# A change to a kernel

A Trainium2 kernel in raw Bass. Each change is traced through the code before it is run; then its result is given, and at the end why.

## The inputs

From the reference program:

~~~python
kernel_name = 'mk_xattn_ffn_d2_seqx_r8_2bdd24'
~~~

The reference program's inputs, by name, type and shape:

~~~text
x: float32 [4, 256, 256]
ctx_1024: float32 [4, 256, 128]
mask_BxS2_bf1: bool [4, 256]
L0_xattn_Wq: float32 [256, 2048]
L0_xattn_Wk: float32 [128, 1024]
L0_xattn_Wv: float32 [128, 1024]
L0_xattn_Wo: float32 [2048, 256]
L0_ffn_gate_w: float32 [8, 256]
L0_ffn_w_gate: float32 [8, 256, 176]
L0_ffn_w_up: float32 [8, 256, 176]
L0_ffn_w_down: float32 [8, 176, 256]
L0_ffn_shgate_w: float32 [256]
L0_ffn_shw_gate: float32 [256, 352]
L0_ffn_shw_up: float32 [256, 352]
L0_ffn_shw_down: float32 [352, 256]
L1_xattn_in_proj_w: float32 [256, 128]
L1_xattn_conv_w: float32 [256, 1, 4]
L1_xattn_conv_b: float32 [256]
L1_xattn_x_proj_w: float32 [40, 256]
L1_xattn_dt_proj_w: float32 [256, 8]
L1_xattn_dt_proj_b: float32 [256]
L1_xattn_A_log: float32 [256, 16]
L1_xattn_D: float32 [256]
L1_ffn_gate_w: float32 [256, 768]
L1_ffn_up_w: float32 [256, 768]
L1_ffn_down_w: float32 [768, 256]
L1_ffn_gate_scale: float32 [768]
L1_ffn_up_scale: float32 [768]
L1_ffn_down_scale: float32 [256]
~~~

## The kernel

This version passes the check below. Parts that the changes do not touch are left out, as marked.

~~~python
from contextlib import ExitStack
import concourse.bass as bass
from concourse import mybir
F32 = mybir.dt.float32
F32R = mybir.dt.float32r
U8 = mybir.dt.uint8
I32 = mybir.dt.int32
ALU = mybir.AluOpType
ACT = mybir.ActivationFunctionType
AX = mybir.AxisListType
P = 128
B, T, D = 4, 256, 256
C = 128
H, G = 16, 8
TT = T // P
DB = D // P
E, HE, HS = 8, 176, 352
J0 = -(-(E * HE + HS) // P)
HID1 = 768
J1 = HID1 // P
NS, RANK, TAPS = 16, 8, 4
ET = 2
PAIR = 2 * T
# ... lines 24 to 34 stand in the diff
         -0.13674769705383674, 0.07836166801762622, -0.02958850739253811, 0.005253457797007794]
SMALL = [
# ... lines 37 to 41 left out
SMALL_COLS = 0
for _name, _n in SMALL:
# ... lines 44 to 50 stand in the diff
ITEMS = ffn_items()
# ... lines 52 to 61 stand in the diff
            beside.setdefault((b - 1) * G - 5 + n, []).append(step)
# ... lines 63 to 72 stand in the diff
        if i < UNITS:
            steps.append(("S", i))
        if i + 1 < UNITS:
# ... lines 76 to 82 stand in the diff
            steps.append(("T", i - 2))
        if 3 <= i <= UNITS + 2:
# ... lines 85 to 87 left out
        if i >= 4:
            steps.append(("O", i - 4))
            if (i - 4) % G == G - 1:
                steps.append(("res", (i - 4) // G))
# ... lines 92 to 103 stand in the diff
            steps.append(("sum", v - 1))
        steps += beside.pop(i, [])
        if i == UNITS:
            steps.append(("comb", 0))
# ... lines 108 to 114 stand in the diff
    for m, (k, j) in enumerate(ITEMS):
# ... lines 116 to 125 stand in the diff
                v += 1
                steps += [("scanB", v)] if v < 2 * NS else []
                steps.append(("sum", v - 1))
# ... lines 129 to 141 stand in the diff
                a, b = 2 * p, 2 * p + 1
                tail = [[("stat", (2, a)), ("ynorm", a), ("stat", (2, b)), ("ymul", a), ("ynorm", b)],
# ... lines 144 to 150 left out
def build_program(nc, x, ctx_n, ctx_t, fold_w, ffn_w, small, expert_sel, mask, down_scale, out):
    stack = ExitStack()
    with stack:
        def sb(name, shape, dt=F32):
            return stack.enter_context(nc.sbuf_tensor(name, shape, dt))
        def sem(name):
            return stack.enter_context(nc.semaphore(name))
        xs = sb("xs", [P, B * TT, D])
        cn = [sb(f"cn_{s}", [P, B * TT, C], F32R) for s in ("hi", "lo")]
        ct = [sb(f"ct_{s}", [P, B * T], F32R) for s in ("hi", "lo")]
        stage = sb("stage", [P, 2560])
        stage_fold = stage[:, :].rearrange("p (s n) -> p s n", s=2)
        stage_ffn = stage[:, 0:3 * FFN_COLS].rearrange("p (s n) -> p s n", s=3)
        mw = [sb(f"mw_{s}", [P, G * 512], F32R) for s in ("hi", "lo")]
        nw = [sb(f"nw_{s}", [P, G * 512], F32R) for s in ("hi", "lo")]
        xnt = [sb(f"xnt_{s}", [P, DB, B * T], F32R) for s in ("hi", "lo")]
        qt = [sb(f"qt_{s}", [P, 2, 512], F32R) for s in ("hi", "lo")]
        prob = sb("prob", [P, 4, 512])
        probs = [prob[:, 0:2, :], prob[:, 2:4, :], stage[:, 1536:2560].rearrange("p (h n) -> p h n", h=2)]
        pt = [sb(f"pt_{s}", [P, TT, 2, T], F32R) for s in ("hi", "lo")]
        ot = [sb(f"ot_{s}", [P, 2, 512], F32R) for s in ("hi", "lo")]
        sm = sb("sm", [P, SMALL_COLS])
        mask_sb = sb("mask_sb", [P, B * T], U8)
        mask_bias = sb("mask_bias", [P, 2, T])
        mask_any = sb("mask_any", [P, B])
        dscale = sb("dscale", [P, D])
        s_min = sb("s_min", [P, 3, 4])
        dhalf = sb("dhalf", [P, ET])
        neg_ident = sb("neg_ident", [P, P], F32R)
# ... lines 180 to 187 left out
        xc = front[:, 0:2, :]
# ... lines 189 to 191 left out
        dtt = sb("dtt", [P, ET, 512])
        dtu = sb("dtu", [P, ET, 512])
        ys = sb("ys", [P, ET, B * T])
        bc = sb("bc", [P, 512], F32R)
        sel = sb("sel", [P, NS, P], F32R)
        ring = sb("ring", [P, 4, 512])
        acoef = sb("acoef", [P, ET, NS])
        lg = sb("lg", [P, 4, 10])
        ex = sb("ex", [P, 4, 10])
# ... lines 201 to 206 stand in the diff
        rw = [sb(f"rw_{s}", [P, DB * 10], F32R) for s in ("hi", "lo")]
        ucoef = sb("ucoef", [P, J1])
        gcoef = sb("gcoef", [P, J1])
        ysb = mask_bias
        in_split = [sb(f"in_split_{s}", [P, ET * P], F32R)[:, :] for s in ("hi", "lo")]
        q1c = cmp_[:, :]
        bank = [stack.enter_context(nc.psum_tensor(f"bank{i}", [P, 512], F32)) for i in range(8)]
        misc = bank[7]
        def small_(name):
            a, b = SMALL_AT[name]
            return sm[:, a:b]
        ident = small_("ident")
        in_w, xp_w = small_("in_w"), small_("xp_w")
        dt_w = small_("dt_w")[0:RANK, :]
        conv_w, conv_b, dt_b, d_skip = (small_(n) for n in ("conv_w", "conv_b", "dt_b", "d_skip"))
# ... lines 222 to 225 left out
        esel = nw[0][0:64, 0:J0 * P]
        combt = [nw[0][0:64, J0 * P:J0 * P + 512], nw[1][0:64, 0:512]]
        HID_AT = J0 * P + 512
# ... lines 229 to 241 stand in the diff
        xn_ready, xt_hi = sem("xn_ready"), sem("xt_hi")
        q_filled, q_hi, q_lo = sem("q_filled"), sem("q_hi"), sem("q_lo")
        s_filled, s_masked, q_left = sem("s_filled"), sem("s_masked"), sem("q_left")
        p_exp, p_inv, p_norm = sem("p_exp"), sem("p_inv"), sem("p_norm")
        t_filled, t_hi, t_lo = sem("t_filled"), sem("t_hi"), sem("t_lo")
        v_filled, o_hi, o_lo, o_summed = (sem(n) for n in ("v_filled", "o_hi", "o_lo", "o_summed"))
        res_done = sem("res_done")
        mbias_ready = sem("mbias_ready")
        pre_tanh, pre_u, pre_bc_hi, pre_dtl, pre_na, pre_e, dt_ready, dtu_ready = (
            sem(n) for n in ("pre_tanh", "pre_u", "pre_bc_hi", "pre_dtl", "pre_na", "pre_e", "dt_ready", "dtu_ready"))
        a_exp, sel_ready = sem("a_exp"), sem("sel_ready")
        b_ready, da_ready, dbu_ready, scanned, hc_ready, y_added = (
            sem(n) for n in ("b_ready", "da_ready", "dbu_ready", "scanned", "hc_ready", "y_added"))
        yg_norm, yg_tanh, yg_ready = sem("yg_norm"), sem("yg_tanh"), sem("yg_ready")
        lg_ready, lg_exp, cm_ready, ct_hi = (sem(n) for n in ("lg_ready", "lg_exp", "cm_ready", "ct_hi"))
        w_hi, w_lo = sem("w_hi"), sem("w_lo")
        q1_scale, q1_round, w1_ready = sem("q1_scale"), sem("q1_round"), sem("w1_ready")
        g_filled, u_filled, c_filled = sem("g_filled"), sem("u_filled"), sem("c_filled")
        h_tanh, h_g, h_u, h_c, h_hi, h_lo = (sem(n) for n in ("h_tanh", "h_g", "h_u", "h_c", "h_hi", "h_lo"))
# ... lines 261 to 272 stand in the diff
        ffn_slot = {key: (n % 3, n // 3 + 1) for n, key in enumerate(ffn_loads)}
        block = stack.enter_context(nc.Block())
# ... lines 275 to 286 stand in the diff
            for g in range(2, G):
                sp.wait_ge(n_filled, g - 1)
                sp.dma_start(stage_fold[:, g % 2, :], fold_w[g]).then_inc(fold_in[g % 2], 16)
            for n, (kind, a) in enumerate(ffn_loads):
                if n == 0:
                    sp.wait_ge(n_filled, G)
# ... lines 293 to 305 left out
        def _(pe):
            def three(bank_ap, a, b, start, stop, skip=False):
                terms = [(a[0], b[0])]
                if b[1] is not None:
                    terms.append((a[0], b[1]))
                if a[1] is not None:
                    terms.append((a[1], b[0]))
                for n, (l, r) in enumerate(terms):
                    last = nc.tensor.matmul(bank_ap, l, r, start=start and n == 0, stop=stop and n == len(terms) - 1,
                                            skip_group_check=skip)
                return last
            def take_misc(key):
                if use[key]:
                    pe.wait_ge(misc_done, use[key])
            def fold(g):
                pe.wait_ge(fold_in[g % 2], 16 * (g // 2 + 1))
                wq = stage_fold[:, g % 2, 0:512]
# ... lines 323 to 338 stand in the diff
                    pe.wait_ge(small_in, 16)
                pe.wait_ge(xn_ready, ln_no[arg] + 1)
# ... lines 341 to 345 left out
                last.then_inc(misc_filled, 1)
            def conv(arg):
                p, e = arg
# ... lines 349 to 371 stand in the diff
                nc.tensor.matmul(misc[:, :], sel[64:128, v % NS, :], bc[64:128, :], start=True, stop=True).then_inc(misc_filled, 1)
            def q_part(u):
                b, g = divmod(u, G)
                pe.wait_ge(misc_done, use[("ln", (0, b))] + 1)
# ... lines 376 to 379 left out
                for h in range(2):
                    for d in range(DB):
                        at = g * 512 + (h * DB + d) * P
                        last = three(bank[1][:, h * T:(h + 1) * T], [w[:, at:at + P] for w in mw],
                                     [w[:, d, b * T:(b + 1) * T] for w in xnt], h == 0 and d == 0, d == DB - 1, skip=True)
# ... lines 385 to 390 stand in the diff
                b, g = divmod(u, G)
                pe.wait_ge(q_lo, u + 1)
# ... lines 393 to 400 left out
            def t_part(u):
                pe.wait_ge(p_norm, u + 1)
                for h in range(2):
# ... lines 404 to 407 left out
                    for t in range(TT):
                        for s in range(TT):
                            last = nc.tensor.transpose(bank[4 + h][:, s * T + t * P:s * T + (t + 1) * P],
                                                       probs[u % 3][:, h, t * T + s * P:t * T + (s + 1) * P], ident)
                    last.then_inc(t_filled, 1)
# ... lines 413 to 418 stand in the diff
                    last = three(bank[6][:, :], [w[:, b * TT + s, :] for w in cn],
                                 [w[:, s, :, :].rearrange("p h t -> p (h t)") for w in pt], s == 0, s == TT - 1)
                last.then_inc(v_filled, 1)
            def o_part(u):
# ... lines 423 to 426 left out
                for t in range(TT):
                    for h in range(2):
                        last = three(bank[0][:, t * D:(t + 1) * D],
                                     [w[:, u % 2, h * T + t * P:h * T + (t + 1) * P] for w in ot],
# ... lines 431 to 444 stand in the diff
                pe.wait_ge(cm_ready, p + 1)
                for t in range(4):
                    last = nc.tensor.transpose(misc[0:64, t * P:(t + 1) * P], cm[:, t, :], ident)
                last.then_inc(misc_filled, 1)
            def g_part(m):
# ... lines 450 to 500 left out
            def yt(b):
                take_misc(("yt", b))
                pe.wait_ge(yg_ready, b + 1)
                for t in range(TT):
# ... lines 505 to 512 stand in the diff
        @block.scalar
        def _(act):
            def copy(dst, src, scale=1.0):
                return nc.scalar.activation(dst, src, ACT.Copy, scale=scale)
# ... lines 517 to 535 stand in the diff
                    act.wait_ge(q_filled, G * (b + 1))
# ... lines 537 to 539 left out
                copy(xnt[0][:, :, b * T:(b + 1) * T], misc[:, :].rearrange("p (d t) -> p d t", d=DB)).then_inc(xt_hi, 1)
            def link(ins):
                chain[0] += 1
# ... lines 543 to 562 stand in the diff
                nc.scalar.activation(xc[:, :, :], xc[:, :, :], ACT.Relu).then_inc(pre_e, 1)
            def scan_b(v):
# ... lines 565 to 577 left out
            def q_part(u):
# ... lines 579 to 585 left out
            def e_part(u):
# ... lines 587 to 594 left out
            def t_part(u):
                for h in range(2):
# ... lines 597 to 599 left out
                    copy(pt[0][:, :, h, :], bank[4 + h][:, :].rearrange("p (s t) -> p s t", s=TT)).then_inc(t_hi, 1)
            def v_part(u):
                act.wait_ge(v_filled, u + 1)
# ... lines 603 to 608 stand in the diff
            def comb(p):
# ... lines 610 to 615 left out
            def w_part(m):
                slot, times = ffn_slot[("W", m)]
# ... lines 618 to 623 left out
            def g_part(m):
# ... lines 625 to 637 left out
                copy(hid[0][m % 3], prob[:, m % 4, :]).then_inc(h_hi, 1)
            def ynorm(b):
                act.wait_ge(yg_norm, b + 1)
# ... lines 641 to 648 stand in the diff
        @block.vector
        def _(dve):
            v_ = nc.vector
            chain = [0]
            def link(ins):
                chain[0] += 1
                ins.then_inc(v_chain, 1)
                dve.wait_ge(v_chain, chain[0])
            def misc_ready(key):
# ... lines 658 to 684 stand in the diff
                    dve.wait_ge(x_in, 16 if b == 0 else 32)
                for t in range(TT):
                    last = v_.bn_stats(bn[:, t, :], xs[:, b * TT + t, :])
                link(last)
                for t in range(TT):
                    last = v_.bn_aggr(mv[:, t, :], bn[:, t, :])
                link(last)
                v_.tensor_scalar(rstd[:, :].unsqueeze(2), mv[:, :, 1:2], EPS, None, ALU.add).then_inc(mv_ready, 1)
            def normalise(arg):
                kind, b = arg
# ... lines 695 to 702 left out
            def norm(arg):
                normalise(arg).then_inc(xn_ready, 1)
                xn_use[0] = use[("ln", arg)] + 1
            def ln(arg):
                kind, b = arg
                dve.wait_ge(xt_hi, ln_no[arg] + 1)
                at = slice(b * T, (b + 1) * T)
                v_.tensor_tensor(xnt[1][:, :, at], misc[:, :].rearrange("p (d t) -> p d t", d=DB),
                                 xnt[0][:, :, at].bitcast(F32), ALU.subtract).then_inc(misc_done, 1)
            def conv(arg):
                p, e = arg
                misc_ready(("in", p, e))
                if p and e == 0:
                    dve.wait_ge(scanned, 2 * NS)
                    dve.wait_ge(dbu_ready, 2 * NS)
                w = conv_w[:, e * TAPS:(e + 1) * TAPS]
                link(v_.tensor_scalar(xc[:, e, :], misc[:, :], w[:, TAPS - 1:TAPS], conv_b[:, e:e + 1], ALU.mult, ALU.add))
                for back in range(1, TAPS):
                    o = xc[:, e, :].rearrange("p (b l) -> p b l", b=2)[:, :, back:T]
                    i = misc[:, :].rearrange("p (b l) -> p b l", b=2)[:, :, 0:T - back]
                    last = v_.scalar_tensor_tensor(o, i, w[:, TAPS - 1 - back:TAPS - back], o, ALU.mult, ALU.add)
# ... lines 724 to 732 stand in the diff
                                                   ALU.mult, ALU.subtract)
                last.then_inc(misc_done, 1)
            def softplus(arg):
# ... lines 736 to 745 stand in the diff
                    v_.memset(da.rearrange("p e (b l) -> p (e b) l", b=2)[:, :, 0:1], 0.0).then_inc(dtu_ready, 1)
            def scan_c(v):
# ... lines 748 to 754 left out
                for e in range(ET):
# ... lines 756 to 758 left out
                    v_.tensor_tensor(s, s, misc[:, :], ALU.mult).then_inc(hc_ready if e == 0 else misc_done, 1)
            def q_part(u):
                b, g = divmod(u, G)
# ... lines 762 to 767 stand in the diff
                b, g = divmod(u, G)
                if g == 0:
                    dve.wait_ge(mbias_ready, b + 1)
                for h in range(2):
                    dve.wait_ge(s_filled, 2 * u + h + 1)
                    if u >= 3 and h == 0:
                        dve.wait_ge(t_filled, 2 * (u - 2))
                    if u == 2 and h == 0:
                        dve.wait_ge(n_filled, G)
                    if u == 0 and h == 0:
                        dve.wait_ge(ctx_lo, 1)
                    for t in range(TT):
                        i = 2 * h + t
                        last = v_.tensor_tensor_reduce(
                            out=probs[u % 3][:, h, t * T:(t + 1) * T], in0=bank[2 + h][:, t * T:(t + 1) * T],
# ... lines 783 to 785 left out
            def t_part(u):
# ... lines 787 to 790 left out
            def i_part(u):
# ... lines 792 to 795 left out
            def v_part(u):
                dve.wait_ge(o_hi, u + 1)
                v_.tensor_tensor(ot[1][:, u % 2, :], bank[6][:, :], ot[0][:, u % 2, :].bitcast(F32), ALU.subtract).then_inc(o_lo, 1)
            def res(b):
# ... lines 800 to 835 left out
            def g_part(m):
# ... lines 837 to 847 left out
                else:
                    v_.tensor_scalar(t, t, ucoef[:, j:j + 1], None, ALU.mult).then_inc(h_c, 1)
            def w1_part(j):
                slot, times = ffn_slot[("W1", j)]
                dve.wait_ge(ffn_in[slot], 16 * times)
                w = stage_ffn[:, slot, :]
# ... lines 854 to 859 stand in the diff
                    dve.wait_ge(o_summed, UNITS)
                v_.tensor_tensor(w1slot[j], q1c[:, :], w, ALU.add).then_inc(w1_ready, 1)
                dve.wait_ge(w1_ready, j + 1)
            def acc(k):
                p = k % 2
                dve.wait_ge(d_done, LAST[k] + 1)
                for n, bk in enumerate(acc_banks(k)):
                    rows = xs[:, p * 4 + 2 * n:p * 4 + 2 * n + 2, :]
# ... lines 868 to 881 left out
            def ynorm(b):
# ... lines 883 to 890 left out
            def yt(b):
                misc_ready(("yt", b))
# ... lines 893 to 900 stand in the diff
                    do[kind](a)
# ... lines 902 to 907 stand in the diff
                gp.tensor_tensor(s, s, s_inv[:, u % 3, :].unsqueeze(2).to_broadcast([P, 4, T]), ALU.mult).then_inc(p_norm, 1)
# ... lines 909 to 913 left out
            def add(v, e):
# ... lines 915 to 924 left out
            def scan_b(v):
                pool.wait_ge(misc_done, use[("B", v)] + 1)
                if v % NS == 0:
                    pool.wait_ge(dtu_ready, v // NS + 1)
                for e in range(ET):
                    product(v, e)
# ... lines 931 to 937 stand in the diff
            pool.wait_ge(g_const, 1)
            def rstd_part(arg):
                pool.wait_ge(mv_ready, stat_no[arg] + 1)
                gp.tensor_tensor(rstd[:, :], rstd[:, :], neg_half[:, :], ALU.pow).then_inc(rstd_ready, 1)
            def w_part(m):
                slot, times = ffn_slot[("W", m)]
                pool.wait_ge(w_hi, m + 1)
                gp.tensor_tensor(wslot[1][m % WSLOTS], stage_ffn[:, slot, :], wslot[0][m % WSLOTS].bitcast(F32), ALU.subtract).then_inc(w_lo, 1)
# ... lines 946 to 955 stand in the diff
           L0_ffn_w_up, L0_ffn_w_down, L0_ffn_shgate_w, L0_ffn_shw_gate, L0_ffn_shw_up, L0_ffn_shw_down,
# ... lines 957 to 966 left out
    ctx = np.ascontiguousarray(ctx_1024).reshape(B * T, C)
    wq = np.asarray(L0_xattn_Wq).reshape(D, G, 2, P)
    wk = np.asarray(L0_xattn_Wk).reshape(C, G, P)
    wv = np.asarray(L0_xattn_Wv).reshape(C, G, P)
    wo = np.asarray(L0_xattn_Wo).reshape(G, 2, P, D)
    fold_w = np.concatenate([
        wq.transpose(1, 3, 2, 0).reshape(G, P, 2 * D), wo.transpose(0, 2, 1, 3).reshape(G, P, 2 * D),
        wk.transpose(1, 2, 0), wv.transpose(1, 2, 0)], axis=2)
# ... lines 975 to 984 left out
    xp = np.asarray(L1_xattn_x_proj_w)
    xp_t = np.zeros((ET * P, P), f32)
    for at in (0, 32):
        xp_t[:, at:at + RANK + NS] = xp[:RANK + NS].T
    for at in (64, 96):
        xp_t[:, at + RANK:at + RANK + NS] = xp[RANK + NS:].T
    dt_w = np.zeros((P, ET * P), f32)
# ... lines 992 to 995 left out
    lower = np.broadcast_to((np.arange(E)[None, :] < np.arange(E)[:, None]).astype(f32).reshape(1, E * E), (P, E * E))
    sel = np.zeros((P, NS), f32)
    for at in (0, 32, 64, 96):
# ... lines 999 to 1009 left out
    small = np.concatenate([parts[n] for n, _ in SMALL], axis=1)
# ... lines 1011 to 1017 left out
    for name, a in arrays.items():
        given[f"in_{name}"] = a = np.ascontiguousarray(a)
        args.append(nc.dram_tensor(f"in_{name}", a.shape, mybir.dt.from_np(a.dtype), kind="ExternalInput").ap())
# ... lines 1021 to 1024 left out
~~~

## The check

Each version is built for the chip and then run in the instruction-level simulator with its race detector on. The run must end, and the outputs must be finite and agree with the reference within bounds. A version can fail by a data race, a semaphore race, a deadlock, NaN or inf, wrong values, a read of memory that it has not written, or a refusal by the build. The simulator fills memory that was never written with NaN and refuses most reads of bytes that still belong to an earlier tile.

## Change 1, to the kernel above

~~~diff
--- before.py
+++ after.py
@@ -24,11 +24,11 @@
 UNITS = B * G
 FOLD_COLS = 2 * 2 * D + 2 * C
 FFN_COLS = 2 * DB * P + D
-START = (0, 0, 0, 0, 1)
-SOFT = 4
+START = (0, 0, 0, 0, 0, 1, 1, 1)
+SOFT = 5
 WSLOTS = 5
-W_AT = ((0, 29), (1, 30), (2, 31), (3, 32), (4, 33))
-ATT_SCANS = 28
+W_AT = ((0, 30), (1, 31), (2, 32), (3, 33), (4, 34))
+ATT_SCANS = 20
 EPS = 1e-5
 MASKED = 1e30
 LOG1P = [0.9999999705406568, -0.49999501516786626, 0.3331927134249427, -0.2484436989243044, 0.19111431080478863,
@@ -44,7 +44,7 @@
     SMALL_AT[_name] = (SMALL_COLS, SMALL_COLS + _n)
     SMALL_COLS += _n
 def ffn_items():
-    order = START + (1, 0) * (J0 - 1 - START.count(0)) + (0,)
+    order = START + (0, 1) * (J0 - 2 - START.count(0)) + (0, 0)
     order += (1,) * (J0 - order.count(1))
     items = [(k, order[:m].count(k)) for m, k in enumerate(order)]
     return items + [(k, j) for k in (2, 3) for j in range(J1)]
@@ -52,10 +52,24 @@
 LAST = [max(m for m, (k, _) in enumerate(ITEMS) if k == phase) for phase in range(4)]
 def timeline():
     norm = lambda kind, b: [("stat", (kind, b)), ("norm", (kind, b)), ("ln", (kind, b))]
-    steps = [("ctx", 0)] + norm(0, 0) + [
-        ("conv", (0, 0)), ("conv", (0, 1)), ("fold", 0), ("fold", 1), ("dt", 0), ("fold", 2), ("fold", 3),
-        ("soft", (0, 0)), ("soft", (0, 1)), ("fold", 4), ("fold", 5), ("soft", (0, 2)), ("fold", 6), ("soft", (0, 3)), ("fold", 7)]
-    steps += norm(0, 1) + [("scanB", 0), ("Q", 0), ("R", 0)]
+    prep_steps = lambda p: [
+        [("conv", (p, 0))], [("silu", (p, 0)), ("conv", (p, 1))], [("silu", (p, 1))], [("xp", p)],
+        [("dt", (p, 0)), ("dt", (p, 1))], [("abs", p), ("soft", (p, 0))]] + [[("soft", (p, n))] for n in range(1, SOFT)]
+    first = prep_steps(0)
+    steps = [("stat", (0, 0)), ("ctx", 0), ("norm", (0, 0)), ("fold", 0), ("setup", 0), ("ln", (0, 0)), ("fold", 1)]
+    for g in range(2, G + 2):
+        steps += first.pop(0)
+        steps += [("fold", g)] if g < G else []
+        if g == 5:
+            steps += [("stat", (0, 1))]
+        if g == 6:
+            steps += [("norm", (0, 1))]
+        if g == 7:
+            steps += [("ln", (0, 1))]
+    steps += [("Q", 0), ("R", 0)]
+    for more in first:
+        steps += more
+    steps += [("scanB", 0)]
     beside = {}
     for b in (2, 3):
         for n, step in enumerate(norm(0, b)):
@@ -63,10 +77,12 @@
     for b in (0, 1, 2):
         for n, step in enumerate(norm(1, b)):
             beside.setdefault((b + 1) * G + 5 + n, []).append(step)
-    beside.setdefault(24, []).append(("gate", 0))
+    beside.setdefault(24, []).append(("rows", 0))
+    beside.setdefault(25, []).append(("gate", 0))
+    beside.setdefault(31, []).append(("esel", 0))
     for j, i in W_AT:
         beside.setdefault(i, []).append(("W", j))
-    v, scans, prep, pause = 0, ATT_SCANS, [], 0
+    v, prep = 0, []
     for i in range(UNITS + 4):
         if i + 1 < UNITS:
             steps.append(("Q", i + 1))
@@ -76,7 +92,7 @@
             steps.append(("R", i + 1))
         if i < UNITS:
             steps.append(("E", i))
-        now = v < scans and (i - pause) * scans >= v * UNITS and not prep
+        now = v < ATT_SCANS and not prep
         if now:
             steps.append(("scanC", v))
         if 2 <= i <= UNITS + 1:
@@ -92,12 +108,12 @@
         if now:
             v += 1
             if v == NS:
-                prep = [("conv", (1, 0)), ("conv", (1, 1)), ("dt", 1)] + [("soft", (1, n)) for n in range(SOFT)] + [("scanB", v)]
+                prep = prep_steps(1)
+                prep[-1].append(("scanB", v))
             else:
                 steps.append(("scanB", v))
         elif prep:
-            steps.append(prep.pop(0))
-            pause += 1
+            steps += prep.pop(0)
         if i < UNITS:
             steps.append(("N", i))
         if now:
@@ -108,7 +124,8 @@
         if i > UNITS + 1:
             steps.append(("G", i - UNITS - 2))
     steps.append(("stat", (1, 3)))
-    steps += prep
+    for more in prep:
+        steps += more
     assert not beside, beside
     wq = 0
     tail = []
@@ -116,10 +133,6 @@
         now = m > 2 and v < 2 * NS and m % 2 == 0
         if now:
             steps.append(("scanC", v))
-        if m == 3:
-            steps += [("ln", (1, 3)), ("gate", 1)]
-        if m == 4:
-            steps += [("comb", 1)]
         if m >= 2:
             steps.append(("G", m))
             if now:
@@ -129,13 +142,12 @@
             steps.append(("D", m - 2))
             if ITEMS[m - 2][0] == 1 and ITEMS[m - 2][1] + WSLOTS < J0:
                 steps.append(("W", ITEMS[m - 2][1] + WSLOTS))
-            if m == 2:
-                steps += [("norm", (1, 3))]
+            steps += {2: [("norm", (1, 3))], 3: [("ln", (1, 3)), ("rows", 1)], 4: [("gate", 1), ("comb", 1)]}.get(m, [])
         for q in range(3):
             if m == LAST[q] + 2:
                 steps.append(("acc", q))
-        if m >= 7 and m % 3 == 1 and wq < J1:
-            steps.append(("W1", wq))
+        if m >= 5 and m % 2 and wq < 2 * J1:
+            steps.append(("W1" if wq % 2 == 0 else "W1b", wq // 2))
             wq += 1
         for p in range(2):
             if m == LAST[p] + 2:
@@ -201,6 +213,7 @@
         r1 = sb("r1", [P, 4, 1])
         cmp_ = sb("cmp_", [P, FFN_COLS])
         dtl = cmp_[0:RANK, 0:512]
+        lg_rows = cmp_[0:10, 0:512]
         gt, eq = (cmp_[:, a:a + 4 * E * E].rearrange("p (t e j) -> p t e j", t=4, e=E) for a in (0, 4 * E * E))
         rk = sb("rk", [P, 4, E])
         cm = sb("cm", [P, 4, 64])
@@ -229,13 +242,14 @@
         hid = [[w[:, HID_AT + s * 512:HID_AT + (s + 1) * 512] for s in range(3)] for w in nw]
         def nw_free(cols):
             return UNITS - G + -(-cols // 512)
-        x_in, small_in, ctx_in, mask_in, esel_in, dsc_in = (sem(n) for n in ("x_in", "small_in", "ctx_in", "mask_in", "esel_in", "dsc_in"))
+        x_in, small_in, ctx_in, ctx_n_in, mask_in, esel_in, dsc_in = (sem(n) for n in ("x_in", "small_in", "ctx_in", "ctx_n_in", "mask_in", "esel_in", "dsc_in"))
         fold_in = [sem(f"fold_in{i}") for i in range(2)]
         ffn_in = [sem(f"ffn_in{i}") for i in range(3)]
         out_done = sem("out_done")
         a_chain, v_chain, g_const, q1_added = sem("a_chain"), sem("v_chain"), sem("g_const"), sem("q1_added")
         misc_filled, misc_done = sem("misc_filled"), sem("misc_done")
         ctx_hi, ctx_lo = sem("ctx_hi"), sem("ctx_lo")
+        in_w_hi, in_w_split, ctx_n_hi, coef_ready = (sem(n) for n in ("in_w_hi", "in_w_split", "ctx_n_hi", "coef_ready"))
         m_filled, n_filled = sem("m_filled"), sem("n_filled")
         m_hi, m_lo, n_hi, n_lo = (sem(n) for n in ("m_hi", "m_lo", "n_hi", "n_lo"))
         mv_ready, rstd_ready = sem("mv_ready"), sem("rstd_ready")
@@ -261,12 +275,14 @@
         d_done, acc_done, out_ready = sem("d_done"), sem("acc_done"), sem("out_ready")
         use = {}
         for kind, arg in STEPS:
-            mine = {"ln": [("ln", arg)], "conv": [("in",) + arg] if kind == "conv" else [], "dt": [("xp", arg), ("dt", arg, 0), ("dt", arg, 1)],
-                    "scanB": [("B", arg)], "scanC": [("C", arg)], "yt": [("yt", arg)], "gate": [("lg", arg)], "comb": [("cT", arg)]}.get(kind, [])
+            mine = {"ln": [("ln", arg)], "conv": [("in",) + arg] if kind == "conv" else [], "xp": [("xp", arg)], "dt": [("dt",) + arg] if kind == "dt" else [],
+                    "scanB": [("B", arg)], "scanC": [("C", arg)], "yt": [("yt", arg)], "rows": [("rows", arg)], "gate": [("lg", arg)], "comb": [("cT", arg)]}.get(kind, [])
             for key in mine:
                 use[key] = len(use)
         ln_no = {arg: n for n, arg in enumerate(a for k, a in STEPS if k == "ln")}
         stat_no = {arg: n for n, arg in enumerate(a for k, a in STEPS if k == "stat")}
+        def fold_banks(g):
+            return bank[1 + g % 3], bank[4 + g % 3]
         def acc_banks(k):
             return (bank[0], bank[1]) if k % 2 == 0 else (bank[5], bank[6])
         ffn_loads = [x for x in STEPS if x[0] in ("W", "W1")]
@@ -275,12 +291,13 @@
         @block.sync
         def _(sp):
             sp.dma_start(xs[:, 0:TT, :], x.rearrange("(n p) d -> p n d", p=P)[:, 0:TT, :]).then_inc(x_in, 16)
-            sp.dma_start(sm[:, :], small).then_inc(small_in, 16)
             sp.dma_start(prob[:, 0:2, :].rearrange("p a n -> p (a n)"), ctx_t).then_inc(ctx_in, 16)
-            sp.dma_start(prob[:, 2:4, :].rearrange("p a n -> p (a n)").rearrange("p (n c) -> p n c", c=C),
-                         ctx_n.rearrange("(n p) c -> p n c", p=P)).then_inc(ctx_in, 16)
             for g in range(2):
                 sp.dma_start(stage_fold[:, g, :], fold_w[g]).then_inc(fold_in[g], 16)
+                if g == 0:
+                    sp.dma_start(sm[:, :], small).then_inc(small_in, 16)
+            sp.dma_start(prob[:, 2:4, :].rearrange("p a n -> p (a n)").rearrange("p (n c) -> p n c", c=C),
+                         ctx_n.rearrange("(n p) c -> p n c", p=P)).then_inc(ctx_n_in, 16)
             sp.dma_start(xs[:, TT:, :], x.rearrange("(n p) d -> p n d", p=P)[:, TT:, :]).then_inc(x_in, 16)
             sp.dma_start(mask_sb[:, :], mask.unsqueeze(0).to_broadcast([P, B * T])).then_inc(mask_in, 16)
             sp.dma_start(dscale[:, :], down_scale.unsqueeze(0).to_broadcast([P, D])).then_inc(dsc_in, 16)
@@ -323,16 +340,17 @@
                 wo = stage_fold[:, g % 2, 512:1024]
                 wk = stage_fold[:, g % 2, 1024:1152]
                 wv = stage_fold[:, g % 2, 1152:1280]
-                if g >= 2:
-                    pe.wait_ge(m_lo, g - 1)
+                m_bank, n_bank = fold_banks(g)
+                if g >= 3:
+                    pe.wait_ge(m_lo, g - 2)
                 for h in range(2):
                     for d in range(DB):
-                        last = nc.tensor.matmul(bank[2 + g % 2][:, (h * DB + d) * P:(h * DB + d + 1) * P],
+                        last = nc.tensor.matmul(m_bank[:, (h * DB + d) * P:(h * DB + d + 1) * P],
                                                 wq[:, h * D + d * P:h * D + (d + 1) * P], wk, start=True, stop=True)
                 last.then_inc(m_filled, 1)
-                if g >= 2:
-                    pe.wait_ge(n_lo, g - 1)
-                nc.tensor.matmul(bank[4 + g % 2][:, :], wv, wo, start=True, stop=True).then_inc(n_filled, 1)
+                if g >= 3:
+                    pe.wait_ge(n_lo, g - 2)
+                nc.tensor.matmul(n_bank[:, :], wv, wo, start=True, stop=True).then_inc(n_filled, 1)
             def ln(arg):
                 kind, b = arg
                 if ln_no[arg] == 0:
@@ -349,23 +367,25 @@
                 pair = slice(p * PAIR, (p + 1) * PAIR)
                 if p == 0 and e == 0:
                     pe.wait_ge(ctx_lo, 1)
-                    pe.wait_ge(ctx_in, 32)
-                    pe.wait_ge(sel_ready, 1)
+                    pe.wait_ge(in_w_split, 1)
                 take_misc(("in", p, e))
                 w = [t[:, e * P:(e + 1) * P] for t in in_split]
                 three(misc[:, :], w, (ct[0][:, pair], ct[1][:, pair]), True, True).then_inc(misc_filled, 1)
-            def dt_part(p):
+            def xp(p):
                 take_misc(("xp", p))
                 pe.wait_ge(pre_u, 2 * p + 2)
                 for e in range(ET):
                     last = nc.tensor.matmul(misc[:, :], xp_w[:, e * P:(e + 1) * P], uu[:, e, :], start=e == 0, stop=e == ET - 1)
                 last.then_inc(misc_filled, 1)
+            def dt_part(arg):
+                p, e = arg
                 pe.wait_ge(pre_dtl, p + 1)
-                for e in range(ET):
-                    take_misc(("dt", p, e))
-                    nc.tensor.matmul(misc[:, :], dt_w[:, e * P:(e + 1) * P], dtl[:, :], start=True, stop=True).then_inc(misc_filled, 1)
+                take_misc(("dt", p, e))
+                nc.tensor.matmul(misc[:, :], dt_w[:, e * P:(e + 1) * P], dtl, start=True, stop=True).then_inc(misc_filled, 1)
             def scan_b(v):
                 take_misc(("B", v))
+                if v == 0:
+                    pe.wait_ge(sel_ready, 1)
                 nc.tensor.matmul(misc[:, :], sel[0:64, v % NS, :], bc[0:64, :], start=True, stop=True).then_inc(misc_filled, 1)
             def scan_c(v):
                 take_misc(("C", v))
@@ -385,6 +405,8 @@
                 last.then_inc(q_filled, 1)
             def r_part(u):
                 pe.wait_ge(q_hi, u + 1)
+                if u == 0:
+                    pe.wait_ge(sel_ready, 1)
                 nc.tensor.matmul(bank[1][:, :], neg_ident[:, :], qt[0][:, u % 2, :], start=False, stop=True,
                                  skip_group_check=True).then_inc(q_left, 1)
             def s_part(u):
@@ -413,6 +435,8 @@
             def v_part(u):
                 b = u // G
                 pe.wait_ge(t_lo, 2 * u + 2)
+                if u == 0:
+                    pe.wait_ge(sel_ready, 1)
                 if u:
                     pe.wait_ge(o_lo, u)
                 for s in range(TT):
@@ -431,14 +455,19 @@
                                      [w[:, g * 512 + h * D:g * 512 + (h + 1) * D] for w in nw],
                                      g == 0 and t == 0 and h == 0, g == G - 1 and h == 1, skip=True)
                 last.then_inc(o_summed, 1)
+            def rows_part(p):
+                take_misc(("rows", p))
+                pe.wait_ge(misc_done, use[("ln", (1, 2 * p + 1))] + 1)
+                if p == 0:
+                    pe.wait_ge(sel_ready, 1)
+                for d in range(DB):
+                    last = three(misc[0:10, :], [w[:, d * 10:(d + 1) * 10] for w in rw],
+                                 [w[:, d, p * PAIR:(p + 1) * PAIR] for w in xnt], d == 0, d == DB - 1)
+                last.then_inc(misc_filled, 1)
             def gate(p):
                 take_misc(("lg", p))
-                pe.wait_ge(misc_done, use[("ln", (1, 2 * p + 1))] + 1)
                 for t in range(4):
-                    at = p * PAIR + t * P
-                    for d in range(DB):
-                        last = three(misc[:, t * 10:(t + 1) * 10], [w[:, d, at:at + P] for w in xnt],
-                                     [w[:, d * 10:(d + 1) * 10] for w in rw], d == 0, d == DB - 1)
+                    last = nc.tensor.transpose(misc[:, t * 10:(t + 1) * 10], lg_rows[:, t * P:(t + 1) * P], ident[0:10, 0:10])
                 last.then_inc(misc_filled, 1)
             def comb(p):
                 take_misc(("cT", p))
@@ -505,8 +534,8 @@
                     for e in range(ET):
                         last = nc.tensor.transpose(misc[:, t * D + e * P:t * D + (e + 1) * P], ysb[:, e, t * P:(t + 1) * P], ident)
                 last.then_inc(misc_filled, 1)
-            do = {"fold": fold, "ln": ln, "conv": conv, "dt": dt_part, "scanB": scan_b, "scanC": scan_c, "Q": q_part, "S": s_part,
-                  "R": r_part, "T": t_part, "V": v_part, "O": o_part, "gate": gate, "comb": comb, "G": g_part, "D": d_part, "yt": yt}
+            do = {"fold": fold, "ln": ln, "conv": conv, "xp": xp, "dt": dt_part, "scanB": scan_b, "scanC": scan_c, "Q": q_part, "S": s_part,
+                  "R": r_part, "T": t_part, "V": v_part, "O": o_part, "rows": rows_part, "gate": gate, "comb": comb, "G": g_part, "D": d_part, "yt": yt}
             for kind, a in STEPS:
                 if kind in do:
                     do[kind](a)
@@ -517,19 +546,21 @@
             def misc_ready(key):
                 act.wait_ge(misc_filled, use[key] + 1)
             def ctx(_):
-                act.wait_ge(ctx_in, 32)
-                copy(ct[0][:, :], prob[:, 0:2, :].rearrange("p a n -> p (a n)"))
-                copy(cn[0][:, :, :].rearrange("p n c -> p (n c)"),
-                     prob[:, 2:4, :].rearrange("p a n -> p (a n)")).then_inc(ctx_hi, 1)
+                act.wait_ge(ctx_in, 16)
+                copy(ct[0][:, :], prob[:, 0:2, :].rearrange("p a n -> p (a n)")).then_inc(ctx_hi, 1)
+            def setup(_):
                 act.wait_ge(small_in, 16)
-                copy(in_split[0], in_w)
+                copy(in_split[0], in_w).then_inc(in_w_hi, 1)
                 copy(rw[0][:, :], small_("route_w"))
                 nc.scalar.activation(acoef[:, :, :].rearrange("p e n -> p (e n)"), small_("a_log"), ACT.Exp).then_inc(a_exp, 1)
+                act.wait_ge(ctx_n_in, 16)
+                copy(cn[0][:, :, :].rearrange("p n c -> p (n c)"),
+                     prob[:, 2:4, :].rearrange("p a n -> p (a n)")).then_inc(ctx_n_hi, 1)
             def fold(g):
                 act.wait_ge(m_filled, g + 1)
-                copy(mw[0][:, g * 512:(g + 1) * 512], bank[2 + g % 2][:, :]).then_inc(m_hi, 1)
+                copy(mw[0][:, g * 512:(g + 1) * 512], fold_banks(g)[0][:, :]).then_inc(m_hi, 1)
                 act.wait_ge(n_filled, g + 1)
-                copy(nw[0][:, g * 512:(g + 1) * 512], bank[4 + g % 2][:, :]).then_inc(n_hi, 1)
+                copy(nw[0][:, g * 512:(g + 1) * 512], fold_banks(g)[1][:, :]).then_inc(n_hi, 1)
             def ln(arg):
                 kind, b = arg
                 if kind == 1:
@@ -543,20 +574,24 @@
                 ins.then_inc(a_chain, 1)
                 act.wait_ge(a_chain, chain[0])
             chain = [0]
-            def conv(arg):
+            def silu(arg):
                 p, e = arg
                 act.wait_ge(misc_done, use[("in", p, e)] + 1)
                 nc.scalar.activation(dtu[:, e, :], xc[:, e, :], ACT.Tanh, scale=0.5).then_inc(pre_tanh, 1)
-            def dt_part(p):
+            def xp(p):
                 misc_ready(("xp", p))
-                copy(bc[:, :], misc[:, :], 0.5).then_inc(pre_bc_hi, 1)
-                copy(dtl[:, :], misc[0:RANK, :], 0.5).then_inc(pre_dtl, 1)
+                copy(bc[:, :], misc[:, :], 0.5)
+                copy(dtl, misc[0:RANK, :], 0.5).then_inc(pre_dtl, 1)
                 for e in range(ET):
                     act.wait_ge(pre_u, 2 * p + 2)
+                    if p == 0 and e == 0:
+                        act.wait_ge(coef_ready, 1)
                     nc.scalar.activation(ys[:, e, p * PAIR:(p + 1) * PAIR], uu[:, e, :], ACT.Copy, scale=dhalf[:, e:e + 1])
-                for e in range(ET):
-                    misc_ready(("dt", p, e))
-                    nc.scalar.activation(xc[:, e, :], misc[:, :], ACT.Identity, bias=dt_b[:, e:e + 1]).then_inc(misc_done, 1)
+            def dt_part(arg):
+                p, e = arg
+                misc_ready(("dt", p, e))
+                nc.scalar.activation(xc[:, e, :], misc[:, :], ACT.Identity, bias=dt_b[:, e:e + 1]).then_inc(misc_done, 1)
+            def abs_part(p):
                 act.wait_ge(misc_done, use[("dt", p, 1)] + 1)
                 link(nc.scalar.activation(dtt[:, :, :], xc[:, :, :], ACT.Abs))
                 nc.scalar.activation(dtt[:, :, :], dtt[:, :, :], ACT.Exp, scale=-1.0)
@@ -603,6 +638,9 @@
                 if u >= 2:
                     act.wait_ge(o_summed, u - 1)
                 copy(ot[0][:, u % 2, :], bank[6][:, :]).then_inc(o_hi, 1)
+            def rows_part(p):
+                misc_ready(("rows", p))
+                copy(lg_rows, misc[0:10, :]).then_inc(misc_done, 1)
             def gate(p):
                 act.wait_ge(lg_ready, p + 1)
                 nc.scalar.activation(ex[:, :, 0:9], lg[:, :, 0:9], ACT.Exp).then_inc(lg_exp, 1)
@@ -641,8 +679,8 @@
                 if b:
                     act.wait_ge(misc_filled, use[("yt", b - 1)] + 1)
                 nc.scalar.activation(ysb[:, :, :], xn[:, :, :], ACT.Tanh, scale=0.5).then_inc(yg_tanh, 1)
-            do = {"ctx": ctx, "fold": fold, "ln": ln, "conv": conv, "dt": dt_part, "scanB": scan_b, "Q": q_part, "R": r_part, "E": e_part, "T": t_part,
-                  "V": v_part, "gate": gate, "comb": comb, "W": w_part, "G": g_part, "ynorm": ynorm}
+            do = {"ctx": ctx, "setup": setup, "fold": fold, "ln": ln, "silu": silu, "xp": xp, "dt": dt_part, "abs": abs_part, "scanB": scan_b, "Q": q_part, "R": r_part, "E": e_part, "T": t_part,
+                  "V": v_part, "rows": rows_part, "gate": gate, "comb": comb, "W": w_part, "G": g_part, "ynorm": ynorm}
             for kind, a in STEPS:
                 if kind in do:
                     do[kind](a)
@@ -658,27 +696,19 @@
                 dve.wait_ge(misc_filled, use[key] + 1)
             def ctx(_):
                 dve.wait_ge(ctx_hi, 1)
-                v_.tensor_tensor(ct[1][:, :], prob[:, 0:2, :].rearrange("p a n -> p (a n)"), ct[0][:, :].bitcast(F32), ALU.subtract)
-                v_.tensor_tensor(cn[1][:, :, :].rearrange("p n c -> p (n c)"), prob[:, 2:4, :].rearrange("p a n -> p (a n)"),
-                                 cn[0][:, :, :].rearrange("p n c -> p (n c)").bitcast(F32), ALU.subtract).then_inc(ctx_lo, 1)
+                v_.tensor_tensor(ct[1][:, :], prob[:, 0:2, :].rearrange("p a n -> p (a n)"), ct[0][:, :].bitcast(F32), ALU.subtract).then_inc(ctx_lo, 1)
+            def setup(_):
                 dve.wait_ge(a_exp, 1)
-                v_.tensor_tensor(rw[1][:, :], small_("route_w"), rw[0][:, :].bitcast(F32), ALU.subtract)
                 a = acoef[:, :, :]
                 v_.tensor_scalar(a, a, -1.0, None, ALU.mult)
                 v_.tensor_scalar(gcoef[:, :], small_("g_scale"), 0.5, None, ALU.mult)
                 v_.scalar_tensor_tensor(ucoef[:, :], small_("g_scale"), 0.5, small_("u_scale"), ALU.mult, ALU.mult)
-                v_.tensor_scalar(dhalf[:, :], d_skip, 0.5, None, ALU.mult)
-                v_.tensor_scalar(neg_ident[:, :], ident, -1.0, None, ALU.mult)
-                v_.memset(cm[:, :, :], 0.0)
-                v_.tensor_tensor(in_split[1], in_w, in_split[0].bitcast(F32), ALU.subtract)
-                v_.tensor_copy(sel[:, :, :], small_("sel").unsqueeze(2).to_broadcast([P, NS, P])).then_inc(sel_ready, 1)
-                dve.wait_ge(mask_in, 16)
-                v_.reduce_max(mask_any[:, :], mask_sb[:, :].rearrange("p (b t) -> p b t", b=B), AX.X)
+                v_.tensor_scalar(dhalf[:, :], d_skip, 0.5, None, ALU.mult).then_inc(coef_ready, 1)
             def fold(g):
-                for w, b, hi, lo in ((mw, 2, m_hi, m_lo), (nw, 4, n_hi, n_lo)):
+                for w, bk, hi, lo in zip((mw, nw), fold_banks(g), (m_hi, n_hi), (m_lo, n_lo)):
                     at = slice(g * 512, (g + 1) * 512)
                     dve.wait_ge(hi, g + 1)
-                    v_.tensor_tensor(w[1][:, at], bank[b + g % 2][:, :], w[0][:, at].bitcast(F32), ALU.subtract).then_inc(lo, 1)
+                    v_.tensor_tensor(w[1][:, at], bk[:, :], w[0][:, at].bitcast(F32), ALU.subtract).then_inc(lo, 1)
             def stat(arg):
                 kind, b = arg
                 if kind == 0:
@@ -724,9 +754,11 @@
                     if back < TAPS - 1:
                         link(last)
                 last.then_inc(misc_done, 1)
+            def silu(arg):
+                p, e = arg
                 dve.wait_ge(pre_tanh, 2 * p + e + 1)
                 v_.scalar_tensor_tensor(uu[:, e, :], dtu[:, e, :], 1.0, xc[:, e, :], ALU.add, ALU.mult).then_inc(pre_u, 1)
-            def dt_part(p):
+            def xp(p):
                 dve.wait_ge(pre_dtl, p + 1)
                 for a in (32, 96):
                     last = v_.scalar_tensor_tensor(bc[a:a + 32, :], misc[a:a + 32, :], 0.5, bc[a:a + 32, :].bitcast(F32),
@@ -736,10 +768,11 @@
                 p, n = arg
                 if n == 0:
                     dve.wait_ge(pre_e, p + 1)
-                    link(v_.tensor_scalar(dtu[:, :, :], dtt[:, :, :], LOG1P[-1], None, ALU.mult))
-                each = -(-len(LOG1P[:-1]) // SOFT)
-                for c in LOG1P[-2::-1][n * each:(n + 1) * each]:
-                    link(v_.scalar_tensor_tensor(dtu[:, :, :], dtu[:, :, :], c, dtt[:, :, :], ALU.add, ALU.mult))
+                for c in LOG1P[::-1][2 * n:2 * n + 2]:
+                    if c == LOG1P[-1]:
+                        link(v_.tensor_scalar(dtu[:, :, :], dtt[:, :, :], c, None, ALU.mult))
+                    else:
+                        link(v_.scalar_tensor_tensor(dtu[:, :, :], dtu[:, :, :], c, dtt[:, :, :], ALU.add, ALU.mult))
                 if n == SOFT - 1:
                     link(v_.tensor_tensor(dtt[:, :, :], dtu[:, :, :], xc[:, :, :], ALU.add))
                     link(v_.scalar_tensor_tensor(dtu[:, :, :], dtt[:, :, :], 0.5, uu[:, :, :], ALU.mult, ALU.mult))
@@ -762,6 +795,7 @@
                 if g == 0:
                     if u == 0:
                         dve.wait_ge(mask_in, 16)
+                        v_.reduce_max(mask_any[:, :], mask_sb[:, :].rearrange("p (b t) -> p b t", b=B), AX.X)
                     v_.tensor_scalar(mask_bias[:, b % 2, :], mask_sb[:, b * T:(b + 1) * T], 1.0, MASKED,
                                      ALU.subtract, ALU.mult).then_inc(mbias_ready, 1)
             def s_part(u):
@@ -854,6 +888,9 @@
                 link(v_.tensor_scalar(q1c[:, :].bitcast(I32), w.bitcast(I32), 0x7F800000, None, ALU.bitwise_and))
                 link(v_.tensor_scalar(q1c[:, :], q1c[:, :], 2.0 ** -6, 1.5 * 2.0 ** 20, ALU.max, ALU.mult))
                 link(v_.tensor_tensor(w, w, q1c[:, :], ALU.add))
+            def w1b_part(j):
+                slot, times = ffn_slot[("W1", j)]
+                w = stage_ffn[:, slot, :]
                 link(v_.tensor_tensor(w, w, q1c[:, :], ALU.subtract))
                 link(v_.tensor_scalar(q1c[:, :], w, 7.3e35, 0.0, ALU.mult, ALU.mult))
                 if j == 0:
@@ -893,8 +930,8 @@
                 rows = xs[:, b * TT:(b + 1) * TT, :]
                 v_.scalar_tensor_tensor(rows, misc[:, :].rearrange("p (t d) -> p t d", t=TT), 0.5, rows, ALU.mult, ALU.add).then_inc(misc_done, 1)
                 dve.wait_ge(misc_done, use[("yt", b)] + 1)
-            do = {"ctx": ctx, "fold": fold, "stat": stat, "norm": norm, "ln": ln, "conv": conv, "dt": dt_part, "soft": softplus, "scanC": scan_c, "Q": q_part, "S": s_part, "T": t_part,
-                  "I": i_part, "V": v_part, "res": res, "gate": gate, "comb": comb, "G": g_part, "W1": w1_part, "acc": acc,
+            do = {"ctx": ctx, "setup": setup, "fold": fold, "stat": stat, "norm": norm, "ln": ln, "conv": conv, "silu": silu, "xp": xp, "soft": softplus, "scanC": scan_c, "Q": q_part, "S": s_part, "T": t_part,
+                  "I": i_part, "V": v_part, "res": res, "gate": gate, "comb": comb, "G": g_part, "W1": w1_part, "W1b": w1b_part, "acc": acc,
                   "ynorm": ynorm, "ymul": ymul, "yt": yt}
             for kind, a in STEPS:
                 if kind in do:
@@ -902,6 +939,18 @@
         @block.gpsimd
         def _(pool):
             gp = nc.gpsimd
+            def setup(_):
+                lower = lambda dst, src, hi: gp.tensor_tensor(dst, src, hi.bitcast(F32), ALU.subtract)
+                pool.wait_ge(in_w_hi, 1)
+                lower(in_split[1], in_w, in_split[0]).then_inc(in_w_split, 1)
+                gp.tensor_scalar(neg_ident[:, :], ident, -1.0, None, ALU.mult)
+                gp.memset(cm[:, :, :], 0.0)
+                gp.tensor_copy(sel[:, :, :], small_("sel").unsqueeze(2).to_broadcast([P, NS, P]))
+                pool.wait_ge(a_exp, 1)
+                lower(rw[1][:, :], small_("route_w"), rw[0][:, :])
+                pool.wait_ge(ctx_n_hi, 1)
+                lower(cn[1][:, :, :].rearrange("p n c -> p (n c)"), prob[:, 2:4, :].rearrange("p a n -> p (a n)"),
+                      cn[0][:, :, :].rearrange("p n c -> p (n c)")).then_inc(sel_ready, 1)
             def n_part(u):
                 s = probs[u % 3].rearrange("p h (t s) -> p (h t) s", t=TT)
                 pool.wait_ge(p_inv, u + 1)
@@ -931,7 +980,7 @@
             def sum_part(v):
                 for e in range(ET):
                     add(v, e)
-            def esel_load():
+            def esel_load(_):
                 pool.wait_ge(o_summed, nw_free(J0 * P))
                 gp.dma_start(esel, expert_sel).then_inc(esel_in, 16)
             gp.memset(neg_half[:, :], -0.5).then_inc(g_const, 1)
@@ -946,10 +995,8 @@
             def g_part(m):
                 pool.wait_ge(h_hi, m + 1)
                 gp.tensor_tensor(hid[1][m % 3], prob[:, m % 4, :], hid[0][m % 3].bitcast(F32), ALU.subtract).then_inc(h_lo, 1)
-            do = {"stat": rstd_part, "N": n_part, "scanB": scan_b, "sum": sum_part, "W": w_part, "G": g_part}
+            do = {"setup": setup, "esel": esel_load, "stat": rstd_part, "N": n_part, "scanB": scan_b, "sum": sum_part, "W": w_part, "G": g_part}
             for kind, a in STEPS:
-                if (kind, a) == ("comb", 0):
-                    esel_load()
                 if kind in do:
                     do[kind](a)
 def kernel(x, ctx_1024, mask_BxS2_bf1, L0_xattn_Wq, L0_xattn_Wk, L0_xattn_Wv, L0_xattn_Wo, L0_ffn_gate_w, L0_ffn_w_gate,
~~~

### Trace

1. The hunks, in order.
- Constants: START, SOFT=5, W_AT later, ATT_SCANS=20; `ffn_items` reordered.
- `timeline`: new kinds setup, silu, xp, abs, rows, esel, W1b; scans on every unit; norm/ln/gate of (1,3) moved.
- `lg_rows` aliases `cmp_`, as do `dtl`, `gt`, `eq`, `q1c`.
- New semaphores `ctx_n_in`, `in_w_hi`, `in_w_split`, `ctx_n_hi`, `coef_ready`; `use` gains rows, and its xp and dt keys now come from separate steps.
- `fold_banks`: banks 1-3 and 4-6.
- SP: loads reordered, `ctx_n` on its own semaphore.
- PE: fold waits, conv waits, xp/dt split, `sel_ready` waits, `rows_part`, `gate` by transposes.
- ACT: ctx/setup, silu, xp, dt, abs, `rows_part`.
- DVE: setup shrunk, silu, xp, softplus, `reduce_max` moved, W1 split.
- Pool: new setup, esel step.

2. Constants. J0=ceil(1760/128)=14. START has five 0s and three 1s; (0,1)*7 and (0,0) give 14 zeros and 10 ones, then four 1s. LAST[0]=23, LAST[1]=27. LOG1P has nine values; five pairs cover them. W1/W1b at odd m from 5 to 27 give 12 steps, so W1b 5 stands at m=27, ahead of the first phase-2 item at m=28. The counts agree.

3. Prologue by hand. `first` has ten entries; g=2..9 pops eight. Order: ln(0,0), fold1, conv00, fold2, silu0, conv01, fold3, silu1, fold4, xp, fold5, stat(0,1), dt0, dt1, fold6, norm(0,1), abs, soft0, fold7, ln(0,1), soft1, soft2, Q0, R0, soft3, soft4, scanB0. `use`: ln00=0, in00=1, in01=2, xp=3, dt0=4, dt1=5, ln01=6, B0=7. Each has one release in the printed lines except B, whose ACT lines are left out.

4. Can the new DMA order deadlock? PE fold 0 needs `fold_in[0]`; ACT setup needs `small_in` and `ctx_n_in`, all issued before SP's first wait. Pool runs stat(0,0) before setup, so `rstd_ready` does not sit behind `in_w_hi`. `ctx_in` now has one DMA, waited at 16. No cycle appears.

5. Fold banks. Fold g reuses the banks of g-3, and `pe.wait_ge(m_lo, g - 2)` and `pe.wait_ge(n_lo, g - 2)` cover fold g-3: g=3 waits 1, g=7 waits 5. Q0 writes `bank[1]`, last used by fold 6 (1+6%3=1), read by DVE for `m_lo`=7. Q0 waits `misc_done >= use[("ln",(0,0))]+1`, which is early, and the rest of `q_part` (376-379) is left out. But PE ran ln(0,1) before Q0, waiting on `xn_ready` from DVE norm(0,1), which stands after DVE fold 6 and after stat links; Q0 with g=0 also reads only `mw` columns 0:512. Banks 2, 5 (fold 7) and 6 (fold 5): S0 waits `q_lo`, which ACT raises in `r_part`; other waits of `q_part` and `t_part` are left out. Bank use is likely covered.

6. `prob[:, 2:4]` is `probs[1]`; Pool setup now reads it for `cn[1]` and raises `sel_ready`. DVE `s_part(1)` overwrites it. Is that write ordered after Pool's read? `s_part` waits `s_filled >= 3`, raised by PE S1; PE passed `pe.wait_ge(sel_ready, 1)` at R0 earlier in its queue. The chain Pool read, `sel_ready`, PE, `s_filled`, DVE closes it. ACT's read for `cn[0]` precedes through `ctx_n_hi`. `probs[0]` keeps `dve.wait_ge(ctx_lo, 1)`.

7. Pool setup operands are all SBUF. The old DVE wrote `neg_ident`, `sel`, `in_split[1]` as F32R; Pool already writes F32R tiles in `w_part` and `g_part` with `tensor_tensor`. For Pool `tensor_scalar` and `tensor_copy` into F32R the Trainium skill does not say; this is a build risk with no rule against it. `small_in` reaches Pool through `in_w_hi`. `rw[0]` is read after `a_exp`, incremented by the ACT instruction after the copy. `cm` memset reaches DVE gate through `sel_ready`, PE, `misc_filled`. None of the setup instructions reads what another Pool instruction wrote.

8. DVE setup: `acoef` negated in place after `a_exp`, `coef_ready` on the last instruction. ACT xp(0) waits `coef_ready` before `dhalf`; ACT's later scanB stands behind that wait. `ident` for PE ln(0,0) keeps `small_in`.

9. The silu split. DVE conv01 writes `xc[:,1]` while ACT silu0 reads `xc[:,0]`: disjoint. For p=1, ACT silu writes `dtu` after `misc_done` of conv(1,e), which follows `dve.wait_ge(dbu_ready, 2 * NS)`. ACT dt writes `xc` after PE xp, which waited `pre_u`=2p+2. `pre_bc_hi` lost its increment; the printed DVE xp waits `pre_dtl`, raised by the next ACT instruction, as before. ACT abs waits `misc_done` on its own dt1 write.

10. `reduce_max(mask_any)` in DVE `q_part` at u=0 follows `mask_in`. Its reader is left out; it is many linked instructions later at the least if on DVE `res`.

11. Scans: v=0..15 at i=0..15; prep takes i=16..25; scanB16 at i=25; v=16..19 at i=26..29, leaving scanB20 emitted. The FFN loop needs 12 more at even m=4..26; done by m=26, before LAST[1]+2=29 but after LAST[0]+2=25, whose tail is for batches 0,1 from pair 0. Enough slots.

12. `cmp_` aliasing, pair 0/1 interplay. xp(1) at i=19 writes `dtl`; PE dt(1,*) reads it at i=20; rows(0) at i=24 has ACT write `lg_rows` after `misc_filled` of a later PE use. Closed. ln(1,1) stands at 2*8+5+2=23, before rows(0). PE gate takes misc at `use[("lg",0)]`, which counts ACT's `rows` release, so the transposes read finished rows. DVE gate writes `gt`/`eq` over `cmp_` after `misc_filled` of the transposes. xp(1)'s write of `dtl` precedes gate 0. rows(1) at m=3: ACT overwrites `cmp_` last used by DVE gate 0; PE's `take_misc` follows DVE releases of later uses such as ln(1,3). Closed.

13. W1 at m=5 writes `q1c`, all of `cmp_`, on DVE after gate(1) and comb(1) at m=4 in the same queue. DVE gate waited for the PE transposes of `lg_rows`. Is there a same-engine write-after-read against `gt`/`eq`? Linked instructions in lines 800-835 are left out; DVE G5 stands between. Between W1 j and W1b j no other step touches `cmp_`.

14. Staging slot across the split. `ffn_loads` counts W and W1 in three slots; W1b holds its slot two m longer. SP's reuse wait (293-305) is left out and presumably blocks until `w1_ready`. Can that deadlock? W1 0 at m=5, W1b 0 at m=7. W loads come after D of phase-1 items: items 5,6,7,9 give W5 at m=7, W6 at 8, W7 at 9. Loads after W1 0: W5, W6, then W1 1 or W7 at m=9. The third successor stands at m=9, after W1b 0 at m=7. W1 1 at m=9 follows W7; successors are W8 (m=11), W9 (m=13), W1 2 (m=13); W1b 1 is at m=11. Every reuse follows its W1b in step order.

15. `rows_part`: lhsT `rw` [128,10] F32R, rhs 512 columns, output `misc[0:10,:]`, one bank, `start` on the first term only. The gate transposes take [10,128] fp32 with `ident[0:10, 0:10]` into [128,10], word-aligned. A 10-column F32R stationary operand is new; the Trainium skill does not say it is refused. `esel` at i=31 waits `o_summed >= 24+4=28`, O(27) stands at i=31. Reachable.

16. Weighing. No printed line leads to a certain fault. The riskiest new access is DVE's write of `probs[1]` against Pool's read, closed by `pe.wait_ge(sel_ready, 1)` in `r_part`. Remaining risk lies in unseen waits and F32R build rules. The forecast is a pass.

Verdict before the run: it passes the check (chance of passing: 66 in 100).

### Result

The version failed with a semaphore race.

~~~text
SemaphoreRace: DVE (I-4896) waits for semaphore $100 x_in >= 16, which can be met by SP (I-52) (incremented it to 16) and also by SP (I-58) (incremented it to 32): on hardware the wait may pass after either.
~~~

## Trying a fix

The DVE wait in the message is `dve.wait_ge(x_in, 16 if b == 0 else 32)`, taken with 16 by `stat` of (0, 0). SP's I-52 is the load of `xs[:, 0:TT, :]`, and I-58 the load of `xs[:, TT:, :]`. SP issues both before its first wait, so the second increment is ordered neither after DVE's wait nor after the first load's full count; their partial increments may mix. The change put `("stat", (0, 0))` before `("ctx", 0)`. Formerly DVE had first passed `ctx_hi`, behind both context loads, which likely hid the shared count. Here each `xs` load gets its own semaphore: moving `stat` back would undo the order sought and rest on another load's completion. The other printed loads in flight together have separate semaphores after the change.

~~~diff
--- before.py
+++ after.py
@@ -247,4 +247,5 @@
         ffn_in = [sem(f"ffn_in{i}") for i in range(3)]
         out_done = sem("out_done")
+        x_rest_in = sem("x_rest_in")
         a_chain, v_chain, g_const, q1_added = sem("a_chain"), sem("v_chain"), sem("g_const"), sem("q1_added")
         misc_filled, misc_done = sem("misc_filled"), sem("misc_done")
@@ -299,5 +300,5 @@
             sp.dma_start(prob[:, 2:4, :].rearrange("p a n -> p (a n)").rearrange("p (n c) -> p n c", c=C),
                          ctx_n.rearrange("(n p) c -> p n c", p=P)).then_inc(ctx_n_in, 16)
-            sp.dma_start(xs[:, TT:, :], x.rearrange("(n p) d -> p n d", p=P)[:, TT:, :]).then_inc(x_in, 16)
+            sp.dma_start(xs[:, TT:, :], x.rearrange("(n p) d -> p n d", p=P)[:, TT:, :]).then_inc(x_rest_in, 16)
             sp.dma_start(mask_sb[:, :], mask.unsqueeze(0).to_broadcast([P, B * T])).then_inc(mask_in, 16)
             sp.dma_start(dscale[:, :], down_scale.unsqueeze(0).to_broadcast([P, D])).then_inc(dsc_in, 16)
@@ -713,5 +714,5 @@
                 kind, b = arg
                 if kind == 0:
-                    dve.wait_ge(x_in, 16 if b == 0 else 32)
+                    dve.wait_ge(x_in if b == 0 else x_rest_in, 16)
                 for t in range(TT):
                     last = v_.bn_stats(bn[:, t, :], xs[:, b * TT + t, :])
~~~

Each semaphore now has one DMA and reaches only 16, so neither wait can be met by the other load. Batches 1 to 3 wait for the load that holds their rows. One semaphore is added; the core has 256, of which some are reserved. A left-out wait for `x_in` at 32 would deadlock, but none is likely. The larger risk is a second fault hidden in the moved steps or in the new Pool setup; a pass is more likely than not. Chance of passing: 74 in 100.

The patched version passed the check.

The pass confirms that separate semaphores remove the race; the patched version was not run on a chip. The patch cures the fault and gives up nothing of the change. The first try credits `ctx_hi` with the old protection; both context loads were issued after the first `xs` load. Another wait, which came behind both `xs` loads, was `dve.wait_ge(mask_in, 16)`. Its guess that no left-out line waits for `x_in` at 32 agrees with the pass.

## Why change 1 failed

Before the change, `("ctx", 0)` came first, and DVE `ctx` held `dve.wait_ge(mask_in, 16)` on a 128-partition DMA issued after both `xs` loads. This likely protected the wait. The change puts `("stat", (0, 0))` first and also removes that wait from `ctx`.

The rule is in the Trainium skill, "DMA: Bandwidth & Descriptors": each DMA engine adds 1 separately, so where two DMAs in flight share a semaphore, a wait below their total can pass before the first has fully landed. For example, eight engines that have finished both loads give 16 while other partitions are still stale. A chip can therefore be harmed, though the five loads in between likely make it rare (not run).

The trace in hindsight. No step visited `x_in`. Step 3 begins its order at "ln(0,0), fold1" and skips the new first step `("stat", (0, 0))`. Step 4 notes "`ctx_in` now has one DMA, waited at 16" but does not put the same question to `x_in`. Its two increments are printed in the same SP hunk, and its wait at 16 is printed in `stat`.

Step 10 checks that the moved `reduce_max` "follows `mask_in`". It does not ask what else the deleted `dve.wait_ge(mask_in, 16)` in DVE `ctx` had ordered. The trace assumed that an unchanged wait was still safe. Listing the waits ahead of `stat(0,0)` on DVE, before and after the change, would have shown that none remain. Step 16's "No printed line leads to a certain fault" is therefore false.

The recounted numbers in steps 2, 3, 11, 12, 14 and 15 hold. Step 1 lists `norm` of (1,3) as moved, but both versions place it at m == 2; nothing rests on that. The trace named no second fault, and the pass of the patched version showed none.

To carry over. When steps are reordered or a wait is moved, list every semaphore that several DMAs increment and that is waited on below its total. For each such wait, check whether every increment that it does not count is still ordered after the wait or after the increments that it counts. Where an earlier wait on that engine made it safe instead, check that this wait still comes first.
